# A change to a kernel

A Trainium2 kernel in raw Bass. Each change is traced through the code before it is run; then its result is given, and at the end why.

## The inputs

The reference program's inputs, by name, type and shape:

~~~text
L0_attn_x: float32 [8, 512, 128]
L0_attn_wq: float32 [128, 128]
L0_attn_wk: float32 [128, 128]
L0_attn_wv: float32 [128, 128]
L0_attn_wo: float32 [128, 128]
L0_ffn_Wg: float32 [8, 128]
L0_ffn_W1: float32 [8, 352, 128]
L0_ffn_W2: float32 [8, 128, 352]
L0_ffn_W3: float32 [8, 352, 128]
L1_attn_Wq: float32 [128, 128]
L1_attn_Wk: float32 [128, 128]
L1_attn_Wv: float32 [128, 128]
L1_attn_lambda_params: float32 [4]
L1_attn_g1: float32 [128]
L1_attn_g2: float32 [8]
L1_attn_g3: float32 [128]
L1_attn_W1: float32 [128, 128]
L1_attn_W2: float32 [128, 128]
L1_ffn_router_w: float32 [160, 128]
L1_ffn_expert_bias: float32 [160]
L1_ffn_w_gate: float32 [160, 64, 128]
L1_ffn_w_down: float32 [160, 128, 64]
L1_ffn_w_gate_shared: float32 [64, 128]
L1_ffn_w_down_shared: float32 [128, 64]
~~~

## The kernel

This version passes the check below. Parts that the changes do not touch are left out, as marked.

~~~python
import concourse.bass as bass
from concourse import mybir
from contextlib import ExitStack
import numpy as np
F32 = mybir.dt.float32
BF16 = mybir.dt.bfloat16
I32, U32 = mybir.dt.int32, mybir.dt.uint32
ALU = mybir.AluOpType
ACT = mybir.ActivationFunctionType
AX = mybir.AxisListType
P = 128
D = 128
NB = 8
L = 512
T = L // P
H = 16
HD = D // H
HA = HD + 1
E0, HID0 = 8, 352
U0 = E0 * HID0 // P
E1, INTER = 160, 64
TOPK1 = 8
# ... lines 23 to 25 left out
Q = 4
SG = E1 // Q
MORE_PAGES = L * TOPK1 // P
# ... lines 29 to 32 left out
RX, RY, RG, RS = 3, 3, 4, 5
# ... lines 34 to 36 left out
LAMBDA_INIT = 0.8 - 0.6 * float(np.exp(-0.3 * 0))
SCALE1 = 1.0 / float(np.sqrt(D // 2))
PER_BATCH = dict(
# ... lines 40 to 48 left out
    x_loaded=16, xr_loaded=16, x1_stored=16, xn1T_stored=16, scattered=16 * T * TOPK1,
# ... lines 50 to 52 left out
class Seen:
# ... lines 54 to 56 left out
    def value(self, name, count):
        if self.reg is None:
# ... lines 59 to 66 left out
    def lag(self, name, by):
        c = self.count[name] + 1 - by
        return None if c <= 0 and self.reg is None else (self.sems[name][0], self.value(name, c))
    def bank(self, bank):
        return [self.next(n) for n in list(self.readers.pop(bank, []))]
    def loop(self, reg, first):
        self.reg, self.first, self.entry = reg, first, dict(self.count)
    def loop_end(self, trips):
        for n, (_, per) in self.sems.items():
# ... lines 76 to 83 left out
for t in range(T):
    for at, name in ((0, "qkv0"), (1, "rope"), (3, "qk_T"), (4, "qkT_copy"), (6, "scores_a"), (7, "mask_a"),
                     (9, "scores_b"), (10, "mask_b"), (11, "av"), (12, "o_norm"), (14, "o_T"), (14, "oT_copy")):
        STEPS.setdefault(31 + 13 * t + at, []).append((name, t))
    STEPS[31 + 13 * t + 4].append(("weights", t))
RES = {"res_silu", "res_gate", "res_T", "res_add", "res_norm", "res_r1", "xn1_T", "xn1T_copy", "router1", "probs1",
       "topk1a", "topk1b", "rank", "place_a", "place_b", "place_c", "weights", "scatter"}
# ... lines 91 to 123 stand in the diff
    for s in table.get(u, []):
        name, t = s if isinstance(s, tuple) else (s, 0)
        if kind(name, t) in want:
            yield name, t
def build(nc, a, out):
    ctx, first = ExitStack(), ExitStack()
    with ctx:
# ... lines 131 to 141 left out
        wgs, wds = keep("wgs", [P, INTER]), keep("wds", [INTER, D])
        wqkv1, wf1, wf2 = keep("wqkv1", [P, 3 * D]), keep("wf1", [P, D]), keep("wf2", [P, D])
        g1c, g2r, g3r, lam = keep("g1c", [P, 1]), keep("g2r", [P, HD]), keep("g3r", [P, D]), keep("lam", [P, 4])
        coef, lw = keep("coef", [P, HD]), keep("lw", [P, 4])
        g2w, g2q, g23 = keep("g2w", [P, D]), keep("g2q", [P, HD]), keep("g23", [P, D])
        ident, zero = keep("ident", [P, P]), keep("zero", [P, D])
        neg_half, pause, ppause = keep("neg_half", [P, H]), keep("pause", [P, 1]), keep("ppause", [P, 1])
        r1all, nr1all = keep("r1all", [P, NB, T]), keep("nr1all", [P, NB, T])
        w8all, idxy = keep("w8all", [P, NB, T * TOPK1]), keep("idxy", [P, NB, T * 8], U32)
# ... lines 151 to 155 left out
        before, onesb = sb("before", [P, P], BF16), sb("onesb", [P, P], BF16)
        cosr, sinr = sb("cosr", [P, T, HD]), sb("sinr", [P, T, HD])
        causal, headm, blockd = sb("causal", [P, P]), sb("headm", [P, 4]), sb("blockd", [P, H * HA])
# ... lines 159 to 166 left out
        rA, rB, rr, qk, vaug = sb("rA", [P, 2 * D]), sb("rB", [P, 2 * D]), sb("rr", [P, 2 * D]), sb("qk", [P, 2 * D]), sb("vaug", [P, H, HA])
        qkT, qm, att = sb("qkT", [P, 2 * P]), sb("qm", [P, 4, P]), sb("att", [P, 4, 4 * P])
        attf = att[:].rearrange("p g c -> p (g c)")
        dn, rc, o0, oT = sb("dn", [P, H]), sb("rc", [P, H]), sb("o0", [P, H, HD]), sb("oT", [P, L])
        state, stmp = sb("state", [P, H * HA]), sb("stmp", [P, H * HA])
# ... lines 172 to 175 left out
        w8, terms = sb("w8", [P, T, TOPK1]), sb("terms", [P, TERMS, E1])
# ... lines 177 to 188 left out
        limit, base, scr = sb("limit", [P, E1]), sb("base", [P, E1]), sb("scr", [P, E1])
# ... lines 190 to 193 left out
        xin, xsh = keep("xin", [P, L]), keep("xsh", [P, L])
        xg, xT = keep("xg", [P, RX, Q, D]), keep("xT", [P, 2, Q * P])
        h, hT = keep("h", [P, 2, Q * P]), keep("hT", [P, 2, Q * P])
        ys, y8 = keep("ys", [P, RY, Q, D]), keep("y8", [P, RG, TOPK1, D])
        neg, pos1, v1 = keep("neg", [P, T, 2 * D]), keep("pos1", [P, T, 2 * D]), keep("v1", [P, T, D])
        prod, kv, kvc = keep("prod", [P, 2, HD * D]), keep("kv", [P, 2, HD * HD]), keep("kvc", [P, 2, HD * HD])
        at1, sq, sqg = keep("at1", [P, T * H, HD]), keep("sq", [P, T * H, HD]), keep("sqg", [P, T * H, HD])
        sh2, inv = keep("sh2", [P, T * H]), keep("inv", [P, T * H])
        ms, hms, rt, rsd = (keep(n, [P, T * H + T]) for n in ("ms", "hms", "rt", "rsd"))
        bits = keep("bits", [P, T * H + T], I32)
        a1b, a1T = keep("a1b", [P, T, D]), keep("a1T", [P, L])
        gl = a1T
        s1b, sg = keep("s1b", [P, RS, T, D]), keep("sg", [INTER, L])
        x1f, og = keep("x1f", [P, T, D]), keep("og", [P, T, D])
        acc = wff[:, GZ:GZ + T * D].rearrange("p (t d) -> p t d", t=T)
        rows = dram("rows", (NJ * P, D))
        y_d = dram("y_rows", (NJ * P, D))
        tab_d = dram("tile_table", (2, JB * P), I32)
        x1_d = dram("x1_d", (NB, P, T, D))
        xn1T_d = dram("xn1T_d", (NB, P, L))
        gy = ctx.enter_context(nc.psum_tensor("GY", [P, 2, 512], F32))
        G = [gy[:, 0, :], gy[:, 1, :]]
        ps = {n: ctx.enter_context(nc.psum_tensor(n, [P, 512], F32)) for n in ("B", "V", "ACC", "U", "X0", "X1")}
# ... lines 217 to 222 stand in the diff
        once = {n: ctx.enter_context(nc.semaphore(n)) for n in ("const_ready", "zero_ready", "coef_in", "coef_exp", "neg_ready",
                                                                "tab_ready", "tab_out", "first_done")}
        two = {n: ctx.enter_context(nc.semaphore(n)) for n in STAGE2}
        small = [(wqkv0, "wqkv0"), (wr0, "wr0"), (ident, "ident"), (identb, "identb"), (cosr, "cosr"), (sinr, "sinr"),
                 (causal, "causal"), (headm, "headm"), (blockd, "blockd"), (wo0, "wo0"), (sel0, "sel0"),
                 (wqkv1, "wqkv1"), (wf1, "wf1"), (wf2, "wf2"), (wr1, "wr1"), (bias1, "bias1"), (g1c, "g1c"),
# ... lines 229 to 248 left out
        def _(sp):
            seen = Seen(sems)
            def load(dst, src, name):
                sp.dma_start(dst, src).then_inc(sem[name], 16)
            load(xs[:], x_v[0], "x_loaded")
            load(xr[:], x_v[0], "xr_loaded")
            for t, n in small:
                sp.dma_start(t[:], a[n]).then_inc(loaded["small"], 16)
            for t, n in ((w1_0, "w1_0"), (w3_0, "w3_0"), (w2_0, "w2_0")):
                sp.dma_start(t, a[n]).then_inc(loaded["f0"], 16)
            sp.wait_ge(once["zero_ready"], 1)
            def clear(pages_d, first, n, name):
                sp.dma_start(pages_d.rearrange("(j p) d -> p j d", p=P)[:, bass.ds(first, n), :], zero[:].unsqueeze(1).broadcast_to([P, n, D]))\
                    .then_inc(loaded[name], 16)
            clear(rows, 0, FIRST_PAGES, "zeros")
            sp.dma_start(wgz[:, 0:GZ // 2], a["wgz"][:, 0:GZ // 2]).then_inc(loaded["wg"], 16)
            for t, n in ((wd_1, "wd_1"), (wgs, "wgs"), (wds, "wds")):
                sp.dma_start(t[:], a[n]).then_inc(loaded["w1"], 16)
            def f0(b, units, want, more_x=True):
                if "res" in want:
                    sp.wait_ge(*seen.next("x1_ready"))
# ... lines 270 to 272 left out
                if "pre" in want:
                    sp.wait_ge(*seen.next("xn0_ready"))
                    if more_x:
                        load(xs[:], x_v[b + 2], "x_loaded")
                if "res" in want:
                    sp.wait_ge(*seen.next("xn1T_ready"))
# ... lines 279 to 285 left out
            with sp.Fori(3, NB - 2) as g:
# ... lines 287 to 291 left out
            sp.wait_ge(sem["acc_done"], NB)
            sp.dma_start(wgz[:, GZ // 2:GZ], a["wgz"][:, GZ // 2:GZ]).then_inc(loaded["wg"], 16)
            f0(NB, False, {"res"})
            sp.wait_ge(sem["x1_stored"], 16 * NB)
            sp.wait_ge(sem["xn1T_stored"], 16 * NB)
            sp.wait_ge(once["first_done"], 1)
            rows_v = rows.rearrange("(g p q) d -> g p q d", q=Q, p=P)
# ... lines 299 to 305 stand in the diff
                    sp.wait_ge(two["xt_ps"], n - RX + 1)
                sp.dma_start(xg[:, n % RX, :, :], rows_v[n]).then_inc(two[f"xg{n % RX}"], 16)
            def store_y(n):
                sp.wait_ge(two["y_ready"], n + 1)
                sp.dma_start(y_v[n], ys[:, n % RY, :, :]).then_inc(two[f"yst{n % RY}"], 16)
            def load_end(b):
                if b:
                    sp.wait_ge(two["sg_ps"], b)
                sp.dma_start(xsh[:], xn1T_d[b]).then_inc(two["xsh_loaded"], 16)
            def store_out(b, t0, t1, k):
                sp.wait_ge(two["out_ready"], k)
                sp.dma_start(out_v[b][:, t0:t1, :], og[:, t0:t1, :]).then_inc(two["out_stored"], 16)
                if b + 1 < NB:
                    sp.dma_start(x1f[:], x1_d[b + 1]).then_inc(two["x1f_loaded"], 16)
            load_xin(0)
            sp.wait_ge(once["tab_ready"], 1)
            sp.dma_start(tab_d.rearrange("f (k p) -> p f k", p=P), tabi[:], allow_slow_non_contiguous=True).then_inc(once["tab_out"], 16)
            sp.wait_ge(once["tab_out"], 16)
            sp.dma_start(tabs[:], tab_d.unsqueeze(0)).then_inc(loaded["tab"], 16)
            sp.wait_ge(sem["scattered"], 16 * T * TOPK1 * NB)
            sp.wait_ge(loaded["zeros"], 16 * NB)
# ... lines 327 to 332 stand in the diff
                    load_rows(s + 2)
# ... lines 334 to 353 stand in the diff
            def reuse(bank):
                for s, v in seen.bank(bank):
                    pe.wait_ge(s, v)
            def transposes(bank, src, name):
                for t in range(T):
                    last = nc.tensor.transpose(ps[bank][:, t * P:(t + 1) * P], src(t), ident[:])
                last.then_inc(sem[name], 1)
# ... lines 361 to 365 left out
            def s_router0(t):
                pe.wait_ge(*seen.next("xn0T_ready"))
                reuse("X1")
                for t in range(T):
                    last = nc.tensor.matmul(X1[:, t * E0:(t + 1) * E0], xn0Tn[:, t * P:(t + 1) * P], wr0[:], start=True, stop=True)
                last.then_inc(sem["lg0_ps"], 1)
                seen.readers["X1"] = ["e0_in"]
            def s_cw0_T(t):
# ... lines 374 to 376 left out
                for t in range(T):
                    last = nc.tensor.transpose(xb[0:3 * E0, t * P:(t + 1) * P],
                                               cwp0[:, t, :, :].rearrange("p a e -> p (a e)"), identb[:])
                last.then_inc(sem["cw0T_ps"], 1)
# ... lines 381 to 386 left out
            def s_qk_T(t):
                pe.wait_ge(*seen.next("qk0_ready"))
                reuse("X1")
                nc.tensor.transpose(X1[:, 0:P], qk[:, 0:D], ident[:])
                nc.tensor.transpose(X1[:, P:2 * P], qk[:, D:2 * D], ident[:]).then_inc(sem["qkT0_ps"], 1)
                seen.readers["X1"] = ["qkT0_ready", "qm_ready"]
            def score(g, bank):
                reuse(bank)
                nc.tensor.matmul(ps[bank][:, :], qkT[32 * g:32 * g + 32, P:2 * P], qm[32 * g:32 * g + 32, :, :],
                                 start=True, stop=True).then_inc(sem["sc_ps"], 1)
                seen.readers[bank] = ["at_ready"]
            def s_scores_a(t):
                pe.wait_ge(*seen.next("qkT0_ready"))
                pe.wait_ge(*seen.next("qm_ready"))
                if t:
                    pe.wait_ge(*seen.next("state_ready"))
                    reuse("V")
                    nc.tensor.matmul(V[:, 0:H * HA], qkT[:, 0:P], state[:], start=True, stop=False, skip_group_check=True)
# ... lines 405 to 411 left out
            def score_now(g, bank):
                nc.tensor.matmul(ps[bank][:, :], qkT[32 * g:32 * g + 32, P:2 * P], qm[32 * g:32 * g + 32, :, :],
                                 start=True, stop=True).then_inc(sem["sc_ps"], 1)
                seen.readers[bank] = []
            def s_av(t):
                pe.wait_ge(*seen.next("at_ready", 2))
                reuse("V")
                if t < T - 1:
                    nc.tensor.matmul(X0[:, 0:H * HA], qk[:, D:2 * D], vaug[:].rearrange("p h m -> p (h m)"), start=True, stop=True)
                    seen.readers["X0"] = ["state_read"]
                for h in range(H):
                    last = nc.tensor.matmul(V[:, h * HA:(h + 1) * HA], att[:, h // 4, (h % 4) * P:(h % 4 + 1) * P], vaug[:, h, :],
                                            start=(t == 0 and h == 0), stop=(h == H - 1), skip_group_check=True)
                last.then_inc(sem["av_ps"], 1)
                seen.readers["V"] = ["o0_ready"]
            def s_o_T(t):
                pe.wait_ge(*seen.next("o0_ready"))
                reuse("X1")
                nc.tensor.transpose(X1[:, 0:P], o0[:].rearrange("p h m -> p (h m)"), ident[:]).then_inc(sem["oT_ps"], 1)
# ... lines 431 to 446 left out
            def s_router1(t):
# ... lines 448 to 450 left out
                for t in range(T):
                    bank = (X0, V)[t // 2]
                    last = nc.tensor.matmul(bank[:, (t % 2) * E1:(t % 2 + 1) * E1], xn1Tn[:, t * P:(t + 1) * P], wr1[:],
                                            start=True, stop=True)
                last.then_inc(sem["lg1_ps"], 1)
                seen.readers["X0"], seen.readers["V"] = ["lg1a_ready"], ["lg1b_ready"]
            def s_rank(t):
# ... lines 458 to 465 left out
                for t in range(T):
                    last = nc.tensor.matmul(V[:, 0:E1], onesb[:], chosen[:, t, :], start=(t == 0), stop=(t == T - 1))
                last.then_inc(sem["rank_ps"], 1)
# ... lines 469 to 524 left out
            def turn(n):
# ... lines 526 to 528 left out
                for q in range(Q):
                    last = nc.tensor.transpose(XT[:, q * P:(q + 1) * P], xg[:, n % RX, q, :], ident[:])
                last.then_inc(two["xt_ps"], 1)
            def gate(n):
                if n == SG:
                    pe.wait_ge(loaded["tab"], 16)
                at = columns(0, n, (E1 + E1 // 2 - 2) * INTER) if n >= SG else None
# ... lines 536 to 540 left out
                for q in range(Q):
                    x = xT[:, n % 2, q * P:(q + 1) * P]
                    if n < SG:
                        e = n * Q + q
                        at_e = (e // 2 * 3 + e % 2 * 2) * INTER
                        half = slice(e % 2 * INTER, (e % 2 + 1) * INTER)
                        last = nc.tensor.matmul(HP[half, q // 2 * P:(q // 2 + 1) * P], wgz[:, at_e:at_e + INTER], x, start=True, stop=True)
                    else:
                        last = nc.tensor.matmul(HP[:, q * P:(q + 1) * P], x, wgz[:, bass.ds(at[q], 2 * INTER)], start=True, stop=True)
                last.then_inc(two["gt_ps"], 1)
            def turn_h(n):
# ... lines 552 to 554 left out
                for q in range(Q):
                    last = nc.tensor.transpose(HTP[:, q * P:(q + 1) * P], h[:, n % 2, q * P:(q + 1) * P], ident[:])
                last.then_inc(two["ht_ps"], 1)
            def down_first(n):
# ... lines 559 to 561 left out
                for q in range(Q):
                    e = n * Q + q
                    half = slice(e % 2 * INTER, (e % 2 + 1) * INTER)
                    last = nc.tensor.matmul(gy[:, q % 2, q // 2 * P:(q // 2 + 1) * P], h[half, n % 2, q // 2 * P:(q // 2 + 1) * P],
                                            wd_1[half, e // 2 * D:(e // 2 + 1) * D], start=True, stop=True)
                last.then_inc(two["y_ps"], 1)
            def down(n):
                at = columns(1, n, (E1 // 2 - 1) * D)
                pe.wait_ge(two["ht_ready"], n - SG + 1)
                pe.wait_ge(two["y_ready"], n if n == SG else n - 1)
                for q in range(Q):
                    last = nc.tensor.matmul(gy[:, n % 2, q * P:(q + 1) * P], hT[:, n % 2, q * P:(q + 1) * P],
# ... lines 574 to 596 stand in the diff
                for t in range(T):
                    last = nc.tensor.matmul(A0[:, t * P:(t + 1) * P], gl[:, t * P:(t + 1) * P], wf2[:], start=True, stop=True)
# ... lines 599 to 613 stand in the diff
                    turn(s)
                if 0 <= s - 1 < NG:
                    gate(s - 1)
                if 0 <= s - 2 < SG:
                    down_first(s - 2)
                if SG <= s - 2 < NG:
                    turn_h(s - 2)
                if SG <= s - 3 < NG:
                    down(s - 3)
                for name, b, t in AFTER.get(s, []):
# ... lines 624 to 626 left out
        def _(act):
            seen = Seen(sems)
            def copy(dst, src, after, name):
                if after:
                    act.wait_ge(*seen.next(after))
                nc.scalar.activation(dst, src, ACT.Copy).then_inc(sem[name], 1)
# ... lines 633 to 640 left out
            def s_rope(t):
                act.wait_ge(*seen.next("rope_ready"))
                nc.scalar.activation(qk[:], rr[:], ACT.Relu).then_inc(sem["qk0_ready"], 1)
                copy(vaug[:, :, 0:HD], X0[:, 2 * D:3 * D].rearrange("p (h m) -> p h m", h=H), None, "v0_ready")
# ... lines 645 to 651 left out
            def s_res_silu(t):
                act.wait_ge(*seen.next("acc_done"))
                nc.scalar.activation(gT[:], ACC[:, :], ACT.Silu).then_inc(sem["gT0_ready"], 1)
# ... lines 655 to 661 left out
            steps = {n[2:]: f for n, f in locals().items() if n.startswith("s_")}
# ... lines 663 to 666 left out
            def f0(b, units, want):
                for s in range(4 * U0):
                    u, part = divmod(s, 4)
                    if units and part == 1:
# ... lines 671 to 673 left out
                        nc.scalar.activation(hs[:, u % 2, :], G[u % 2][:, :], ACT.Silu).then_inc(sem["silu_ready"], 1)
# ... lines 675 to 681 left out
            def copy_x(n):
# ... lines 683 to 685 left out
                nc.scalar.activation(xT[:, n % 2, :], XT[:, :], ACT.Copy).then_inc(two["xt_ready"], 1)
            def silu(n):
# ... lines 688 to 693 left out
                nc.scalar.activation(h[:, n % 2, 0:w], HP[:, 0:w], ACT.Silu).then_inc(two["h_ready"], 1)
            def copy_h(n):
# ... lines 696 to 698 left out
                nc.scalar.activation(hT[:, n % 2, :], HTP[:, :], ACT.Copy).then_inc(two["ht_ready"], 1)
            def copy_y(n):
                act.wait_ge(two["y_ps"], n + 1)
                if n >= RY:
                    act.wait_ge(two[f"yst{n % RY}"], 16 * (n // RY))
                if n < SG:
                    nc.scalar.activation(ys[:, n % RY, :, :].rearrange("p (a b) d -> p b a d", b=2),
                                         gy[:, :, 0:2 * D].rearrange("p b (a d) -> p b a d", d=D), ACT.Copy).then_inc(two["y_ready"], 1)
                else:
# ... lines 708 to 720 stand in the diff
                nc.scalar.activation(neg[:], neg[:], ACT.Exp, scale=-1.0).then_inc(two["ex_ready"], 1)
            def d_a_T(b, t):
                act.wait_ge(two["aT_ps"], b + 1)
                nc.scalar.activation(a1T[:], A0[:, :], ACT.Copy).then_inc(two["aT_ready"], 1)
            def d_up(b, t):
                act.wait_ge(two["h1_ps"], b + 1)
                nc.scalar.activation(gl[:], A1[:, :], ACT.Gelu).then_inc(two["gl_ready"], 1)
            def d_shared_up(b, t):
                act.wait_ge(two["sg_ps"], b + 1)
                nc.scalar.activation(sg[:], A2[0:INTER, :], ACT.Silu).then_inc(two["sg_ready"], 1)
# ... lines 731 to 739 stand in the diff
                    copy_x(s)
                if 0 <= s - 1 < NG:
                    silu(s - 1)
                if SG <= s - 2 < NG:
                    copy_h(s - 2)
                if 0 <= s - 2 < SG:
                    copy_y(s - 2)
                if SG <= s - 3 < NG:
                    copy_y(s - 3)
                for name, b, t in AFTER.get(s, []):
# ... lines 750 to 752 left out
        def _(pool):
# ... lines 754 to 768 left out
            def s_scatter(t):
                pool.wait_ge(*seen.next("idx_ready"))
                waited("pool_link")
                for t in range(T):
                    for k in range(TOPK1):
                        pool.indirect_dma_start(rows, bass.IndirectOffsetOnAxis(ap=idx[:, t * 8 + k:t * 8 + k + 1], axis=0), xn1[:, t, :], None)\
                            .then_inc(sem["scattered"], 16)
            steps = {n[2:]: f for n, f in locals().items() if n.startswith("s_")}
# ... lines 777 to 789 left out
            for b in range(NB):
                groups = GATHER0 + GSTEP * b
                for r in range(RY):
                    pool.wait_ge(two[f"yst{r}"], 16 * len(range(r, groups, RY)))
                for t in range(T):
                    i = b * T + t
                    if i >= RG:
                        pool.wait_ge(two["y8_used"], i - RG + 1)
                    for k in range(TOPK1):
                        pool.indirect_dma_start(y8[:, i % RG, k, :], None, y_d[0:groups * Q * P, :], bass.IndirectOffsetOnAxis(
                            ap=idxy[:, b, t * 8 + k:t * 8 + k + 1], axis=0)).then_inc(two[f"gath{i % RG}"], 16)
        @block.vector
        def _(dve):
            seen = Seen(sems)
            LK = ["dve_link"]
            def link(ins):
                seen.next(LK[0])
                ins.then_inc(sem[LK[0]], 1)
                return ins
# ... lines 809 to 814 left out
            def ask(ins, name="rsq"):
                ins.then_inc(sem[name + "_in"], 1)
# ... lines 817 to 827 left out
            def norm_take(src, dst, name):
                take()
                for t in range(T):
                    last = nc.vector.tensor_scalar(dst[:, t, :], src[:, t, :], mv[:, t, 0:1], rs[:, t:t + 1], ALU.subtract, ALU.mult)
                last.then_inc(sem[name], 1)
# ... lines 833 to 845 left out
            def s_exp0(t):
# ... lines 847 to 850 left out
                nc.vector.tensor_tensor(l0[:], lgt, mx0[:].unsqueeze(2).broadcast_to([P, T, E0]), ALU.subtract).then_inc(sem["e0_in"], 1)
# ... lines 852 to 889 left out
            def s_qkT_copy(t):
                dve.wait_ge(*seen.next("qkT0_ready"))
                nc.vector.tensor_tensor(qm[:], qkT[:, 0:P].unsqueeze(1).broadcast_to([P, 4, P]),
                                        headm[:].unsqueeze(2).broadcast_to([P, 4, P]), ALU.mult).then_inc(sem["qm_ready"], 1)
            def mask(g):
                dve.wait_ge(*seen.next("sc_ps"))
                nc.vector.tensor_tensor(att[:, g, :].rearrange("p (r i) -> p r i", r=4),
                                        (X0, X1)[g % 2][:, :].rearrange("p (r i) -> p r i", r=4),
                                        causal[:].unsqueeze(1).broadcast_to([P, 4, P]), ALU.mult).then_inc(sem["at_ready"], 1)
# ... lines 899 to 904 left out
            def s_o_norm(t):
# ... lines 906 to 910 left out
                if t < T - 1:
                    nc.vector.tensor_tensor(stmp[:], X0[:, 0:H * HA], blockd[:], ALU.mult).then_inc(sem["state_read"], 1)
# ... lines 913 to 943 left out
            def s_probs1(t):
                dve.wait_ge(*seen.next("lg1_ps"))
                for i, (bank, done_) in enumerate(((X0, "lg1a_ready"), (V, "lg1b_ready"))):
                    nc.vector.tensor_tensor(place[:, 2 * i:2 * i + 2, :], bank[:, 0:2 * E1].rearrange("p (t e) -> p t e", t=2),
                                            bias1[:].unsqueeze(1).broadcast_to([P, 2, E1]), ALU.add).then_inc(sem[done_], 1)
# ... lines 949 to 988 left out
            def s_place_b(t):
# ... lines 990 to 997 left out
                for i, (bank, done_) in enumerate(((X0, "ranka_read"), (X1, "rankb_read"))):
                    nc.vector.tensor_tensor(place[:, 2 * i:2 * i + 2, :], bank[:, 0:2 * E1].rearrange("p (t e) -> p t e", t=2),
                                            base[:].unsqueeze(1).broadcast_to([P, 2, E1]), ALU.add).then_inc(sem[done_], 1)
# ... lines 1001 to 1042 left out
            steps = {n[2:]: f for n, f in locals().items() if n.startswith("s_")}
# ... lines 1044 to 1087 left out
            link(nc.vector.tensor_scalar(wqkv1[:], wqkv1[:], g1c[:, 0:1], None, ALU.mult))
            dve.wait_ge(once["coef_in"], 2)
            link(nc.vector.tensor_tensor(g2q[:], g2r[:], g2r[:], ALU.mult))
            link(nc.vector.tensor_copy(g2w[:].rearrange("p (h d) -> p h d", h=H), g2r[:].unsqueeze(1).broadcast_to([P, H, HD])))
# ... lines 1092 to 1098 left out
            link(nc.vector.tensor_scalar(coef[:, HD // 2:HD], coef[:, HD // 2:HD], lw[:, 1:2], None, ALU.mult))
# ... lines 1100 to 1103 left out
            link(nc.vector.tensor_scalar(nr1all[:], r1all[:], -1.0, None, ALU.mult))
# ... lines 1105 to 1112 left out
            nc.vector.tensor_scalar(tabi[:, 0, :], hj[:], float(INTER), None, ALU.mult).then_inc(once["tab_ready"], 1)
            dve.wait_ge(once["tab_ready"], 1)
            nc.vector.memset(pause[:], 0.0).then_inc(once["first_done"], 1)
            made = [0]
            def mark(ins):
                made[0] += 1
                ins.then_inc(two["mix_link"], 1)
                return made[0]
            def until(k):
                dve.wait_ge(two["mix_link"], k)
            def d_mix(b, t):
                if t == 0:
                    dve.wait_ge(two["ex_ready"], b + 1)
                    k = mark(nc.vector.scalar_tensor_tensor(pos1[:], neg[:], -1.0, pos1[:], ALU.add, ALU.add))
# ... lines 1127 to 1134 stand in the diff
                    until(k - 1 + u % 2)
                    mark(nc.vector.tensor_reduce(kv[:, u % 2, :], prod[:, u % 2, :].rearrange("p (e h) -> p e h", h=H), AX.X, ALU.add))
# ... lines 1137 to 1153 stand in the diff
            def d_rms(b, t):
                n = T * H
                gq = g2q[:].unsqueeze(1).broadcast_to([P, n, HD])
                k = mark(nc.vector.tensor_tensor(sq[:], at1[:], at1[:], ALU.mult))
                until(k)
                k = mark(nc.vector.tensor_reduce(ms[:, 0:n], sq[:], AX.X, ALU.add))
                kg = mark(nc.vector.tensor_tensor(sqg[:], sq[:], gq, ALU.mult))
                until(k)
                k = mark(nc.vector.tensor_scalar(ms[:, 0:n], ms[:, 0:n], 1.0 / HD, RMS_EPS, ALU.mult, ALU.add))
                until(kg)
                mark(nc.vector.tensor_reduce(sh2[:], sqg[:], AX.X, ALU.add))
                until(k)
                k = mark(nc.vector.reciprocal(inv[:], ms[:, 0:n]))
                until(k)
                k = mark(nc.vector.tensor_tensor(sh2[:], sh2[:], inv[:], ALU.mult))
                until(k)
                k = mark(nc.vector.tensor_reduce(ms[:, n:n + T], sh2[:].rearrange("p (t h) -> p t h", t=T), AX.X, ALU.add))
                until(k)
                k = mark(nc.vector.tensor_scalar(ms[:, n:n + T], ms[:, n:n + T], 1.0 / D, RMS_EPS, ALU.mult, ALU.add))
                until(k)
                mark(nc.vector.tensor_scalar(hms[:], ms[:], -0.5, None, ALU.mult))
                k = mark(nc.vector.tensor_scalar(bits[:], ms[:].bitcast(I32), 1, None, ALU.arith_shift_right))
                until(k)
                k = mark(nc.vector.tensor_scalar(rsd[:].bitcast(I32), bits[:], -1.0, 1597463007.0, ALU.mult, ALU.add))
                for _ in range(3):
                    until(k)
                    k = mark(nc.vector.tensor_tensor(rt[:], rsd[:], rsd[:], ALU.mult))
                    until(k)
                    k = mark(nc.vector.tensor_tensor(rt[:], rt[:], hms[:], ALU.mult))
                    until(k)
                    k = mark(nc.vector.scalar_tensor_tensor(rsd[:], rt[:], 1.5, rsd[:], ALU.add, ALU.mult))
                until(k)
                for u in range(T):
                    mark(nc.vector.scalar_tensor_tensor(sqg[:, u * H:(u + 1) * H, :].rearrange("p h d -> p (h d)"), g23[:],
                                                        rsd[:, n + u:n + u + 1], g2w[:], ALU.mult, ALU.add))
                k = mark(nc.vector.tensor_tensor(sq[:], at1[:], rsd[:, 0:n].unsqueeze(2).broadcast_to([P, n, HD]), ALU.mult))
                if b:
                    dve.wait_ge(two["s1_ready"], b)
# ... lines 1192 to 1232 stand in the diff
                    if name in steps2:
                        steps2[name](b, t)
def kernel(**inputs):
    import numpy as _np
    import concourse.bacc as _bacc
    from concourse import mybir as _mybir
    from concourse.bass_utils import run_bass_kernel_spmd as _run
    i = {k: _np.asarray(v) for k, v in inputs.items()}
    f4 = _np.float32
    import ml_dtypes
# ... lines 1243 to 1248 stand in the diff
    freqs = (_np.arange(L, dtype=f4)[:, None] * inv_freq[None, :]).astype(f4)
    cos, sin = _np.cos(freqs.astype(_np.float64)), _np.sin(freqs.astype(_np.float64))
    cosr = _np.repeat(cos, 2, axis=1)
    sinr = _np.stack([-sin, sin], axis=-1).reshape(L, HD)
    pos = _np.arange(P)
    sel0 = _np.tile((_np.arange(U0 * P)[None, :] // HID0 == _np.arange(E0)[:, None]), (3, 1))
    wgt = i["L1_ffn_w_gate"].reshape(-1, D).T.reshape(P, E1 // 2, 2, INTER)
    wgz = _np.zeros((P, E1 // 2, 3, INTER), dtype=f4)
    wgz[:, :, 0, :], wgz[:, :, 2, :] = wgt[:, :, 0, :], wgt[:, :, 1, :]
    given = {
        "x": i["L0_attn_x"].reshape(NB * L, D),
        "wqkv0": _np.concatenate([i["L0_attn_wq"], i["L0_attn_wk"], i["L0_attn_wv"]], axis=1),
        "wo0": i["L0_attn_wo"],
        "wr0": i["L0_ffn_Wg"].T,
# ... lines 1263 to 1269 stand in the diff
        "bias1": rows(i["L1_ffn_expert_bias"]),
        "g1c": i["L1_attn_g1"].reshape(P, 1),
        "g2r": rows(i["L1_attn_g2"]),
        "g3r": rows(i["L1_attn_g3"]),
        "lam": rows(i["L1_attn_lambda_params"]),
        "wgz": wgz.reshape(P, GZ),
        "wd_1": tiles(i["L1_ffn_w_down"].transpose(0, 2, 1).reshape(-1, D), E1 // 2).reshape(P, -1),
        "wgs": i["L1_ffn_w_gate_shared"].T,
        "wds": i["L1_ffn_w_down_shared"].T,
        "ident": _np.eye(P, dtype=f4),
        "identb": _np.eye(P, dtype=bf),
        "cosr": cosr.astype(f4).reshape(T, P, HD).transpose(1, 0, 2),
        "sinr": sinr.astype(f4).reshape(T, P, HD).transpose(1, 0, 2),
        "causal": (pos[:, None] <= pos[None, :]).astype(f4),
        "headm": ((pos[:, None] // HD) % 4 == _np.arange(4)[None, :]).astype(f4),
        "blockd": (pos[:, None] // HD == _np.arange(H * HA)[None, :] // HA).astype(f4),
        "sel0": sel0.astype(bf),
        "before": (pos[:, None] < pos[None, :]).astype(bf),
        "onesb": _np.ones((P, P), dtype=bf),
        "jcol": (E1 + _np.arange(JB)[None, :] * P + pos[:, None]).astype(f4),
# ... lines 1290 to 1292 left out
    for name, v in given.items():
        v = _np.ascontiguousarray(v)
# ... lines 1295 to 1299 left out
    return r.results[0]["out_dram"].reshape(NB, L, D)
~~~

## The check

Each version is built for the chip and then run in the instruction-level simulator with its race detector on. The run must end, and the outputs must be finite and agree with the reference within bounds. A version can fail by a data race, a semaphore race, a deadlock, NaN or inf, wrong values, a read of memory that it has not written, or a refusal by the build. The simulator fills memory that was never written with NaN and refuses most reads of bytes that still belong to an earlier tile.

## Change 1, to the kernel above

~~~diff
--- before.py
+++ after.py
@@ -91,33 +91,54 @@
 GZ = E1 // 2 * 3 * INTER
 STAGE2 = (
     "xg0", "xg1", "xg2", "xt_ps", "xt_ready", "gt_ps", "h_ready", "ht_ps", "ht_ready", "y_ps", "y_ready", "yst0", "yst1", "yst2",
-    "xin_loaded", "qkv_ps", "elu_ready", "ex_ready", "a_ready", "aT_ps", "aT_ready", "h1_ps", "gl_ready", "o1_ps", "s1_ready",
-    "xsh_loaded", "sg_ps", "sg_ready", "sh_ps", "gath0", "gath1", "gath2", "gath3", "y8_used", "acc_ready", "g_ready",
+    "xin_loaded", "qkv_ps", "elu_ready", "ex_ready", "mixed", "a_ready", "aT_ps", "aT_ready", "h1_ps", "gl_ready", "o1_ps", "s1_ready",
+    "xsh_loaded", "sg_ps", "sg_ready", "sh_ps", "gath0", "gath1", "gath2", "gath3", "w_ready", "y8_used", "acc_ready", "g_ready",
     "x1f_loaded", "out_ready", "out_stored", "mix_link")
 LEAD = 4
+ENDS = ((0, T // 2), (T // 2, T - 1), (T - 1, T))
 GATHER0 = FIRST_PAGES // Q
 GSTEP = MORE_PAGES // Q
 PERIOD0 = GATHER0 + 2
-LAST_SLOT = PERIOD0 + GSTEP * NB
-def attention(b, base, tail):
-    AFTER.setdefault(base, []).append(("qkv", b, 0))
+LAST_SLOT = PERIOD0 + GSTEP * NB + 4
+AFTER = {}
+def plan(slot, *items):
+    AFTER.setdefault(slot, []).extend(items)
+def front(b, slot):
     for t in range(T):
-        AFTER.setdefault(base + t, []).append(("elu", b, t))
-    AFTER[base + T - 1].append(("exp", b, 0))
-    AFTER.setdefault(base + T, []).extend([("mix", b, 0), ("mix", b, 2), ("rms", b, 0)])
+        plan(slot + t, ("qkv", b, t), ("elu", b, t))
+    plan(slot + T - 1, ("exp", b, 0))
+def tail(b, slot):
     for i, name in enumerate(("a_T", "up", "down")):
-        AFTER.setdefault(tail[i], []).append((name, b, 0))
-AFTER = {}
-attention(0, -5, (-1, -1, -1))
+        plan(slot + i, (name, b, 0))
+front(0, -5)
+plan(-1, ("mix", 0, 0), ("mix", 0, 2), ("rms", 0, 0))
 for b in range(1, LEAD):
-    attention(b, 16 * b - 15, (16 * b - 2, 16 * b - 1, 16 * b))
+    front(b, 16 * b - 14)
+    plan(16 * b - 10, ("mix", b, 0), ("s1", b - 1, 0), ("mix", b, 2), ("rms", b, 0))
+    tail(b - 1, 17 * b - 9)
+tail(LEAD - 1, PERIOD0 + 3)
 for b in range(NB):
     base = PERIOD0 + GSTEP * b
-    if b + LEAD < NB:
-        attention(b + LEAD, base, (base + 7,) * 3)
-    AFTER.setdefault(base + 5, []).append(("shared_up", b, 0))
-    AFTER.setdefault(base + 6, []).append(("shared_down", b, 0))
-    AFTER.setdefault(base + 7, []).append(("end", b, 0))
+    more = b + LEAD < NB
+    if more:
+        front(b + LEAD, base)
+        plan(base + 4, ("mix", b + LEAD, 0))
+    if b:
+        plan(base + 4, ("finish", b - 1, 0))
+    if b <= NB - LEAD:
+        plan(base + 4, ("s1", b + LEAD - 1, 0))
+    plan(base + 3, ("shared_up", b, 0))
+    plan(base + 4, ("shared_down", b, 0))
+    plan(base + 5, ("weigh", b, 0))
+    if more:
+        plan(base + 5, ("mix", b + LEAD, 2))
+    plan(base + 7, ("weigh", b, 1))
+    if more:
+        plan(base + 8, ("rms", b + LEAD, 0))
+        tail(b + LEAD, base + 11 if b + LEAD + 1 < NB else base + 10)
+    plan(base + 9, ("weigh", b, 2))
+    plan(base + 10, ("weigh", b, 3), ("end", b, 0))
+plan(LAST_SLOT - 1, ("finish", NB - 1, 0))
 def kind(name, t):
     return "res" if name in RES else "pre"
 def beside(table, u, want):
@@ -217,6 +238,8 @@
         B, V = ps["B"], ps["V"]
         ACC, U, X0, X1 = ps["ACC"], ps["U"], ps["X0"], ps["X1"]
         XT, HP, HTP, A0, A1, A2 = X0, B, V, U, ACC, X1
+        def ending(b, t):
+            return A2 if b < NB - 1 or t < T // 2 else (A0, A1)[t % 2]
         sems = {n: (ctx.enter_context(nc.semaphore(n)), LINKS.get(n, per)) for n, per in PER_BATCH.items()}
         sem = {n: s for n, (s, _) in sems.items()}
         loaded = {n: ctx.enter_context(nc.semaphore(f"{n}_loaded")) for n in ("small", "f0", "wg", "w1", "zeros", "tab")}
@@ -299,7 +322,7 @@
             y_v = y_d.rearrange("(g p q) d -> g p q d", q=Q, p=P)
             def load_xin(b):
                 if b:
-                    sp.wait_ge(two["qkv_ps"], b)
+                    sp.wait_ge(two["qkv_ps"], T * b)
                 sp.dma_start(xin[:], xn1T_d[b]).then_inc(two["xin_loaded"], 16)
             def load_rows(n):
                 if n >= RX:
@@ -327,6 +350,7 @@
             load_rows(0)
             load_rows(1)
             load_end(0)
+            load_xin(1)
             sp.dma_start(x1f[:], x1_d[0]).then_inc(two["x1f_loaded"], 16)
             for s in range(LAST_SLOT):
                 if s + 2 < NG:
@@ -334,20 +358,18 @@
                 if 0 <= s - 4 < NG:
                     store_y(s - 4)
                 for name, b, t in AFTER.get(s - 1, []):
-                    if name == "qkv" and b + 1 < NB:
+                    if name == "exp" and b + 1 < NB:
                         load_xin(b + 1)
                     if name == "shared_up" and b + 1 < NB:
                         load_end(b + 1)
-                if s == 0:
-                    load_xin(1)
                 b = (s - PERIOD0) // GSTEP
-                if s >= PERIOD0 + GSTEP and (s - PERIOD0) % GSTEP == 4:
+                if s >= PERIOD0 + GSTEP and (s - PERIOD0) % GSTEP == 5 and b < NB:
                     store_out(b - 1, 0, T, b)
-            for t in range(T):
-                store_out(NB - 1, t, t + 1, NB + t)
+            for k, (t0, t1) in enumerate(ENDS):
+                store_out(NB - 1, t0, t1, NB + k)
             for r in range(RY):
                 sp.wait_ge(two[f"yst{r}"], 16 * len(range(r, NG, RY)))
-            sp.wait_ge(two["out_stored"], 16 * (NB - 1 + T))
+            sp.wait_ge(two["out_stored"], 16 * (NB - 1 + len(ENDS)))
         @block.tensor
         def _(pe):
             seen = Seen(sems)
@@ -574,23 +596,24 @@
                                             wd_1[:, bass.ds(at[q], D)], start=True, stop=True)
                 last.then_inc(two["y_ps"], 1)
             def d_qkv(b, t):
-                pe.wait_ge(two["xin_loaded"], 16 * (b + 1))
-                if b:
-                    pe.wait_ge(two["s1_ready"], b)
-                if b > LEAD:
-                    pe.wait_ge(two["acc_ready"], b - LEAD)
-                for t in range(T):
-                    nc.tensor.matmul((A0, A1)[t // 2][:, t % 2 * 2 * D:(t % 2 + 1) * 2 * D], xin[:, t * P:(t + 1) * P],
-                                     wqkv1[:, 0:2 * D], start=True, stop=True)
-                    last = nc.tensor.matmul(A2[:, t * D:(t + 1) * D], xin[:, t * P:(t + 1) * P], wqkv1[:, 2 * D:3 * D], start=True, stop=True)
-                last.then_inc(two["qkv_ps"], 1)
+                if t == 0:
+                    pe.wait_ge(two["xin_loaded"], 16 * (b + 1))
+                if t == 0 and b >= 2:
+                    pe.wait_ge(two["s1_ready"], b - 1)
+                if t >= 2:
+                    pe.wait_ge(two["elu_ready"], T * b + t - 1)
+                nc.tensor.matmul((A0, A1)[t % 2][:, 0:3 * D], xin[:, t * P:(t + 1) * P], wqkv1[:], start=True, stop=True)\
+                    .then_inc(two["qkv_ps"], 1)
             def d_a_T(b, t):
                 pe.wait_ge(two["a_ready"], b + 1)
+                if b + 1 < NB:
+                    pe.wait_ge(two["elu_ready"], T * (b + 1) + 3)
                 for t in range(T):
                     last = nc.tensor.transpose(A0[:, t * P:(t + 1) * P], a1b[:, t, :], ident[:])
                 last.then_inc(two["aT_ps"], 1)
             def d_up(b, t):
                 pe.wait_ge(two["aT_ready"], b + 1)
+                pe.wait_ge(two["elu_ready"], T * min(b + 2, NB))
                 nc.tensor.matmul(A1[:, :], wf1[:], a1T[:], start=True, stop=True).then_inc(two["h1_ps"], 1)
             def d_down(b, t):
                 pe.wait_ge(two["gl_ready"], b + 1)
@@ -599,15 +622,25 @@
                 last.then_inc(two["o1_ps"], 1)
             def d_shared_up(b, t):
                 pe.wait_ge(two["xsh_loaded"], 16 * (b + 1))
-                pe.wait_ge(two["ex_ready"], min(b + LEAD + 1, NB))
                 if b:
-                    pe.wait_ge(two["acc_ready"], b)
+                    pe.wait_ge(two["g_ready"], b)
                 nc.tensor.matmul(A2[0:INTER, :], wgs[:], xsh[:], start=True, stop=True).then_inc(two["sg_ps"], 1)
             def d_shared_down(b, t):
                 pe.wait_ge(two["sg_ready"], b + 1)
-                for t in range(T):
-                    last = nc.tensor.matmul(A2[:, t * P:(t + 1) * P], sg[0:INTER, t * P:(t + 1) * P], wds[:], start=True, stop=True)
+                if b == NB - 1:
+                    pe.wait_ge(two["s1_ready"], NB)
+                for t in range(T):
+                    bank = ending(b, t)
+                    last = nc.tensor.matmul(bank[:, t * P:(t + 1) * P], sg[0:INTER, t * P:(t + 1) * P], wds[:],
+                                            start=(t == 0 or bank is not A2), stop=False, skip_group_check=True)
                 last.then_inc(two["sh_ps"], 1)
+            def d_weigh(b, t):
+                i = b * T + t
+                pe.wait_ge(two["w_ready"], i + 1)
+                for k in range(TOPK1):
+                    last = nc.tensor.matmul(ending(b, t)[:, t * D:(t + 1) * D], ident[:], y8[:, i % RG, k, :], start=False, stop=(k == TOPK1 - 1),
+                                            skip_group_check=True)
+                last.then_inc(two["y8_used"], 1)
             steps2 = {n[2:]: f for n, f in locals().items() if n.startswith("d_")}
             for s in range(min(AFTER), LAST_SLOT):
                 if 0 <= s < NG:
@@ -708,13 +741,13 @@
                     nc.scalar.activation(ys[:, n % RY, :, :], gy[:, n % 2, :].rearrange("p (q d) -> p q d", q=Q), ACT.Copy)\
                         .then_inc(two["y_ready"], 1)
             def d_elu(b, t):
-                act.wait_ge(two["qkv_ps"], b + 1)
-                if b and t == 0:
-                    act.wait_ge(two["a_ready"], b)
-                qk_t = (A0, A1)[t // 2][:, t % 2 * 2 * D:(t % 2 + 1) * 2 * D]
+                act.wait_ge(two["qkv_ps"], T * b + t + 1)
+                if b:
+                    act.wait_ge(two["mixed"], T // 2 * (b - 1) + t // 2 + 1)
+                qk_t = (A0, A1)[t % 2][:, 0:2 * D]
                 nc.scalar.activation(neg[:, t, :], qk_t, ACT.Relu, scale=nr1all[:, b, t:t + 1])
                 nc.scalar.activation(pos1[:, t, :], qk_t, ACT.Relu, scale=r1all[:, b, t:t + 1])
-                nc.scalar.activation(v1[:, t, :], A2[:, t * D:(t + 1) * D], ACT.Copy, scale=r1all[:, b, t:t + 1])\
+                nc.scalar.activation(v1[:, t, :], (A0, A1)[t % 2][:, 2 * D:3 * D], ACT.Copy, scale=r1all[:, b, t:t + 1])\
                     .then_inc(two["elu_ready"], 1)
             def d_exp(b, t):
                 act.wait_ge(two["elu_ready"], (b + 1) * T)
@@ -731,9 +764,14 @@
             def d_end(b, t):
                 if b:
                     act.wait_ge(two["out_stored"], 16 * b)
-                for k, (t0, t1) in enumerate(((0, T),) if b < NB - 1 else ((t, t + 1) for t in range(T))):
-                    act.wait_ge(two["acc_ready"], b + k + 1)
-                    nc.scalar.activation(og[:, t0:t1, :], acc[:, t0:t1, :], ACT.Silu).then_inc(two["g_ready"], 1)
+                if b < NB - 1:
+                    act.wait_ge(two["y8_used"], (b + 1) * T)
+                    nc.scalar.activation(og[:], A2[:, :].rearrange("p (t d) -> p t d", t=T), ACT.Silu).then_inc(two["g_ready"], 1)
+                    return
+                for t0, t1 in ENDS:
+                    act.wait_ge(two["y8_used"], b * T + t1)
+                    nc.scalar.activation(og[:, t0:t1, :], ending(b, t0)[:, t0 * D:t1 * D].rearrange("p (t d) -> p t d", d=D), ACT.Silu)\
+                        .then_inc(two["g_ready"], 1)
             steps2 = {n[2:]: f for n, f in locals().items() if n.startswith("d_")}
             for s in range(min(AFTER), LAST_SLOT):
                 if 0 <= s < NG:
@@ -1127,8 +1165,8 @@
                     until(k)
                 pair = (t, t + 1)
                 for u in pair:
-                    kb = pos1[:, u, D:2 * D].rearrange("p (h e) -> p e h", h=H).unsqueeze(2).broadcast_to([P, HD, HD, H])
-                    vb = v1[:, u, :].rearrange("p (h d) -> p d h", h=H).unsqueeze(1).broadcast_to([P, HD, HD, H])
+                    kb = pos1[:, u, D:2 * D].rearrange("p (e h) -> p e h", h=H).unsqueeze(2).broadcast_to([P, HD, HD, H])
+                    vb = v1[:, u, :].rearrange("p (d h) -> p d h", h=H).unsqueeze(1).broadcast_to([P, HD, HD, H])
                     mark(nc.vector.tensor_tensor(prod[:, u % 2, :].rearrange("p (e d h) -> p e d h", e=HD, d=HD), kb, vb, ALU.mult))
                 k = made[0]
                 for u in pair:
@@ -1137,17 +1175,23 @@
                 k = made[0]
                 for u in pair:
                     until(k - 1 + u % 2)
-                    mark(nc.vector.tensor_tensor(kvc[:, u % 2, :].rearrange("p (e d) -> p e d", e=HD), kv[:, u % 2, :].rearrange("p (e d) -> p e d", e=HD),
+                    mark(nc.vector.tensor_tensor(kvc[:, u % 2, :].rearrange("p (d e) -> p e d", e=HD), kv[:, u % 2, :].rearrange("p (e d) -> p e d", e=HD),
                                                  coef[:].unsqueeze(2).broadcast_to([P, HD, HD]), ALU.mult))
                 k = made[0]
                 for u in pair:
                     until(k - 1 + u % 2)
                     qb = pos1[:, u, 0:D].rearrange("p (h e) -> p h e", h=H).unsqueeze(2).broadcast_to([P, H, HD, HD])
-                    kb = kvc[:, u % 2, :].rearrange("p (e d) -> p d e", e=HD).unsqueeze(1).broadcast_to([P, H, HD, HD])
-                    mark(nc.vector.tensor_tensor(prod[:, u % 2, :].rearrange("p (h d e) -> p h d e", h=H, d=HD), qb, kb, ALU.mult))
-                k = made[0]
+                    kb = kvc[:, u % 2, :].rearrange("p (d e) -> p d e", e=HD).unsqueeze(1).broadcast_to([P, H, HD, HD])
+                    ins = nc.vector.tensor_tensor(prod[:, u % 2, :].rearrange("p (h d e) -> p h d e", h=H, d=HD), qb, kb, ALU.mult)
+                    if u == t:
+                        mark(ins)
+                    else:
+                        ins.then_inc(two["mixed"], 1)
                 for u in pair:
-                    until(k - 1 + u % 2)
+                    if u == t:
+                        until(made[0])
+                    else:
+                        dve.wait_ge(two["mixed"], T // 2 * b + t // 2 + 1)
                     mark(nc.vector.tensor_reduce(at1[:, u * H:(u + 1) * H, :].rearrange("p h d -> p (h d)"),
                                                  prod[:, u % 2, :].rearrange("p (c e) -> p c e", e=HD), AX.X, ALU.add))
                 until(made[0])
@@ -1192,41 +1236,31 @@
                 until(k)
                 nc.vector.tensor_tensor(a1b[:].rearrange("p t d -> p (t d)"), sq[:].rearrange("p h d -> p (h d)"),
                                         sqg[:].rearrange("p h d -> p (h d)"), ALU.mult).then_inc(two["a_ready"], 1)
-            def d_down(b, t):
+            def d_s1(b, t):
                 dve.wait_ge(two["a_ready"], b + 1)
                 dve.wait_ge(two["o1_ps"], b + 1)
                 nc.vector.tensor_tensor(s1b[:, b % RS, :, :], a1b[:], A0[:, :].rearrange("p (t d) -> p t d", t=T), ALU.add)\
                     .then_inc(two["s1_ready"], 1)
+            def d_weigh(b, t):
+                i = b * T + t
+                y = y8[:, i % RG, :, :]
+                dve.wait_ge(two[f"gath{i % RG}"], 16 * TOPK1 * (i // RG + 1))
+                nc.vector.tensor_tensor(y, y, w8all[:, b, t * TOPK1:(t + 1) * TOPK1].unsqueeze(2).broadcast_to([P, TOPK1, D]), ALU.mult)\
+                    .then_inc(two["w_ready"], 1)
             def finish(b, t0, t1, k):
                 dve.wait_ge(two["g_ready"], k)
                 o = og[:, t0:t1, :]
                 k = mark(nc.vector.tensor_tensor(o, o, s1b[:, b % RS, t0:t1, :], ALU.mult))
                 until(k)
                 nc.vector.tensor_tensor(o, o, x1f[:, t0:t1, :], ALU.add).then_inc(two["out_ready"], 1)
-            def d_end(b, t):
-                last = b == NB - 1
-                dve.wait_ge(two["sh_ps"], b + 1)
+            def d_finish(b, t):
                 dve.wait_ge(two["s1_ready"], b + 1)
                 dve.wait_ge(two["x1f_loaded"], 16 * (b + 1))
-                for t in range(T):
-                    i = b * T + t
-                    y = y8[:, i % RG, :, :]
-                    dve.wait_ge(two[f"gath{i % RG}"], 16 * TOPK1 * (i // RG + 1))
-                    k = mark(nc.vector.tensor_tensor(y, y, w8all[:, b, t * TOPK1:(t + 1) * TOPK1].unsqueeze(2).broadcast_to([P, TOPK1, D]), ALU.mult))
-                    until(k)
-                    if b and t == 0:
-                        dve.wait_ge(two["g_ready"], b)
-                    nc.vector.tensor_reduce(acc[:, t, :], y.rearrange("p k d -> p d k"), AX.X, ALU.add).then_inc(two["y8_used"], 1)
-                    dve.wait_ge(two["y8_used"], i + 1)
-                    ins = nc.vector.tensor_tensor(acc[:, t, :], acc[:, t, :], A2[:, t * D:(t + 1) * D], ALU.add)
-                    if last or t == T - 1:
-                        ins.then_inc(two["acc_ready"], 1)
-                    else:
-                        mark(ins)
-                    if last:
-                        finish(b, t, t + 1, NB + t)
-                if not last:
+                if b < NB - 1:
                     finish(b, 0, T, b + 1)
+                else:
+                    for k, (t0, t1) in enumerate(ENDS):
+                        finish(b, t0, t1, NB + k)
             steps2 = {n[2:]: f for n, f in locals().items() if n.startswith("d_")}
             for s in range(min(AFTER), LAST_SLOT):
                 for name, b, t in AFTER.get(s, []):
@@ -1243,6 +1277,8 @@
     bf = ml_dtypes.bfloat16
     def tiles(w, n):
         return w.reshape(n, P, D).transpose(1, 0, 2)
+    def by_dim(w):
+        return w.reshape(H, HD, D).transpose(1, 0, 2).reshape(D, D)
     def rows(v):
         return _np.broadcast_to(v.reshape(1, -1), (P, v.size))
     inv_freq = (f4(1.0) / _np.power(f4(10000.0), _np.arange(0, HD, 2, dtype=f4) / f4(HD), dtype=f4)).astype(f4)
@@ -1263,7 +1299,7 @@
         "w1_0": i["L0_ffn_W1"].reshape(-1, D).T,
         "w3_0": i["L0_ffn_W3"].reshape(-1, D).T,
         "w2_0": tiles(i["L0_ffn_W2"].transpose(0, 2, 1).reshape(-1, D), U0),
-        "wqkv1": _np.concatenate([i["L1_attn_Wq"], i["L1_attn_Wk"], i["L1_attn_Wv"]], axis=0).T,
+        "wqkv1": _np.concatenate([i["L1_attn_Wq"], by_dim(i["L1_attn_Wk"]), by_dim(i["L1_attn_Wv"])], axis=0).T,
         "wf1": i["L1_attn_W1"].T,
         "wf2": i["L1_attn_W2"].T,
         "wr1": i["L1_ffn_router_w"].T,
~~~

### Trace

1. Hunks in order.
 - Schedule: `front`, `tail`, `plan`, `LAST_SLOT` + 4, `ENDS`; new semaphores `mixed`, `w_ready`.
 - `ending(b, t)`: bank A2 (X1), or A0/A1 for the last batch.
 - SP: `load_xin` waits `T * b`, is issued after `exp`, and `load_xin(1)` precedes the loop; `store_out` moves to phase 5, with three final pieces.
 - PE: `d_qkv` one matmul per t into A0/A1; new waits in `d_a_T`, `d_up`, `d_shared_up`; `d_shared_down` opens an accumulation; `d_weigh` adds y8 through `ident`.
 - ACT: `d_elu` per t with `mixed`; `d_end` reads PSUM.
 - DVE: k and v layouts in `d_mix`, `kvc` order, `mixed`; `d_s1`, `d_weigh`, `d_finish`.
 - Host: `by_dim` permutes the rows of Wk and Wv.

2. Plan. T=4 and GSTEP=8. `front(0, -5)` takes slots -5..-2, with mix and rms at -1. Front 1 takes slots 2..5, the slot-6 list is mix(1,0), s1(0), mix(1,2), rms(1), and tail 0 takes 8, 9, 10. Does DVE block for ever at s1(0) in slot 6? It waits `o1_ps` 1, made by PE in slot 10. PE's a_T(0) needs `a_ready` 1 (rms at -1) and `elu_ready` 7 (ACT slot 4); up(0) needs 8 (slot 5). ACT's elu(1,t) needs `mixed` 1 or 2, both from slot -1. None needs DVE beyond s1(0), so it ends.

3. Middle trip, period b=1, base. DVE at base+4 runs mix(5,0), finish(0), s1(4). s1(4) needs down(4), PE slot base+5. PE on the way needs `a_ready` 5 (rms(4) at DVE slot base), `elu_ready` 24 and `sg_ready` 2. `d_shared_up` waits `g_ready` 1 from end(0) at base+2, which needs weigh(0,3) at base+2. In base+3, a_T(4) stands before qkv(5,3) and asks only for 4*5+3 = 23, elu(5,2) of base+2. This closes. Last trip: end(7) falls at base+10 and finish(7) at `LAST_SLOT - 1`, which is base+11.

4. Bank A0/A1 reuse. qkv(b,2) waits 4b+1, so elu(b,0) has read A0; qkv(b,3) waits 4b+2. qkv(b,0) for b>=2 waits `s1_ready` b-1, the last reader of A0. For b=1 there is no such wait: can it overwrite A0 under elu(0,2)? ACT's `d_exp` waits `elu_ready` 4 before `copy_x(0)`, and qkv(1,0) in slot 2 follows `gate(0)`, which consumes that copy. The wait inside `gate` is left out, so it is not relied on further. a_T(7) waits `a_ready` 8, and `d_rms` waits `s1_ready` 7 before writing `a1b`, so s1(6) has read A0.

5. Accumulation in A2. `shared_down` uses start only at t=0; the Trainium skill's PSUM page says this clears the bits of the bank over the written quadrants, so t=1..3 overwrite and the eight `weigh` matmuls add. For b=7, t=2 opens A0 and t=3 opens A1, each with start true, after `s1_ready` 8; A1's gelu read precedes down(7) by `gl_ready`. The column slices `t * D` agree in shared_down, weigh and end.

6. y8 and counts. DVE multiplies in place and raises `w_ready` i+1; PE reads and raises `y8_used`; pool waits `i - RG + 1`. The order write, read, refill holds. `out_ready` reaches 7+3=10; SP waits 1..7, then 8, 9, 10; `out_stored` ends at 160. `g_ready` also reaches 10, matching `NB + k`.

7. `mixed`. Two per batch. `elu(b,t)` waits `T // 2 * (b - 1) + t // 2 + 1`; for b=1, t=3 that is 2, from mix(0,2). The final product of u=t+1 carries it; the u=t product precedes it on VectorE, a strict FIFO queue by the Trainium skill's TensorE page. FIFO issue alone is not a completion claim; still, the increment is on the later compute instruction of the same engine, and `norm_take` signals only its last instruction in the same way. The reduce waits are `made[0]` for u=t and `T // 2 * b + t // 2 + 1` for u=t+1, both right.

8. Layout of k and v. `by_dim` reshapes to (H, HD, D) and swaps, so row d*H+h holds head h, dim d. `"p (e h) -> p e h"` and `"p (d h) -> p d h"` read exactly that. `prod` is written as (e d h), and the reduce over h gives kv at flat 8e+d. Correct so far.

9. `kvc`. Before: `kvc` and `kv` both viewed (e d) as [e, d], and the reader took `"p (e d) -> p d e"`, so kb[d, e] = kv[e, d]*coef[e]. After: does the write transpose? The output view is `"p (d e) -> p d e"` and the input view `"p (e d) -> p e d"`. Names do not link operands; instructions pair indices by position. Output (i, j) lies at flat 8i+j, input (i, j) at flat 8i+j, and coef takes i. So kvc[8i+j] = kv[e=i, d=j]*coef[i]: nothing is transposed.

10. Reader: `"p (d e) -> p d e"` then `.unsqueeze(1)`, so kb[d, e] = kvc[8d+e] = kv[e=d, d=e]*coef[d]. Example: kb[0,1] should be kv[1,0]*coef[1], but is kv flat 1, kv[e=0,d=1]*coef[0]. An output view with axes ordered (e, d) over a (d e) layout would be needed, and no other line transposes. q stays (h e), as its unpermuted Wq gives.

11. Effect. at1[h,d] becomes the sum over e of q[h,e]*kv[d,e]*coef[d], the transposed matrix with the lambda weight on the output dim. kv is a product of k and v, not symmetric. The later RMS norm keeps the magnitude of order one, so the error goes through a1b and s1b into every output of the second layer. All reads are of written, finite bytes.

12. Weighing. The schedule, banks and semaphores close on the printed lines; the untransposed `kvc` is certain on every schedule and gives finite but wrong outputs. The forecast is a run that ends and fails the comparison with the reference.

Verdict before the run: it gives wrong values (chance of passing: 4 in 100).

### Result

The version passed the check. It also gave the right result on a Trainium2 chip.

## Why change 1 passed

A near version failed with a data race:

~~~text
PsumBankConflict: PSUM bank conflict (core 0): PE WRITE(X1) and the earlier Activation READ(X1) both use PSUM bank 7, partitions 0-31, and nothing orders them: the earlier instruction is Activation instruction #873 and engine PE is only synchronized with Activation instructions through #872.
Prior Instruction I-10626 : ACT Activation wait:S[y8_used]>=30 out=[dt.float32@og_set:[[512, 128], [1, 256]]] in=[dt.float32@X1_set:[[512, 128], [1, 256]], 0, 1, 0] func=ActivationFunctionType.Silu  update:S[g_ready]++1
[cut]
~~~

From that version to this one (the hunks that bear on the fault; 2 others are left out):

~~~diff
--- before.py
+++ after.py
@@ -96,4 +96,5 @@
     "x1f_loaded", "out_ready", "out_stored", "mix_link")
 LEAD = 4
+ENDS = ((0, T // 2), (T // 2, T - 1), (T - 1, T))
 GATHER0 = FIRST_PAGES // Q
 GSTEP = MORE_PAGES // Q
@@ -238,4 +239,6 @@
         ACC, U, X0, X1 = ps["ACC"], ps["U"], ps["X0"], ps["X1"]
         XT, HP, HTP, A0, A1, A2 = X0, B, V, U, ACC, X1
+        def ending(b, t):
+            return A2 if b < NB - 1 or t < T // 2 else (A0, A1)[t % 2]
         sems = {n: (ctx.enter_context(nc.semaphore(n)), LINKS.get(n, per)) for n, per in PER_BATCH.items()}
         sem = {n: s for n, (s, _) in sems.items()}
@@ -625,6 +628,10 @@
             def d_shared_down(b, t):
                 pe.wait_ge(two["sg_ready"], b + 1)
-                for t in range(T):
-                    last = nc.tensor.matmul(A2[:, t * P:(t + 1) * P], sg[0:INTER, t * P:(t + 1) * P], wds[:], start=True, stop=True)
+                if b == NB - 1:
+                    pe.wait_ge(two["s1_ready"], NB)
+                for t in range(T):
+                    bank = ending(b, t)
+                    last = nc.tensor.matmul(bank[:, t * P:(t + 1) * P], sg[0:INTER, t * P:(t + 1) * P], wds[:],
+                                            start=(t == 0 or bank is not A2), stop=False, skip_group_check=True)
                 last.then_inc(two["sh_ps"], 1)
             def d_weigh(b, t):
@@ -632,5 +639,5 @@
                 pe.wait_ge(two["w_ready"], i + 1)
                 for k in range(TOPK1):
-                    last = nc.tensor.matmul(A2[:, t * D:(t + 1) * D], ident[:], y8[:, i % RG, k, :], start=False, stop=(k == TOPK1 - 1),
+                    last = nc.tensor.matmul(ending(b, t)[:, t * D:(t + 1) * D], ident[:], y8[:, i % RG, k, :], start=False, stop=(k == TOPK1 - 1),
                                             skip_group_check=True)
                 last.then_inc(two["y8_used"], 1)
@@ -762,7 +769,7 @@
                     nc.scalar.activation(og[:], A2[:, :].rearrange("p (t d) -> p t d", t=T), ACT.Silu).then_inc(two["g_ready"], 1)
                     return
-                for t in (0, T // 2):
-                    act.wait_ge(two["y8_used"], b * T + t + T // 2)
-                    nc.scalar.activation(og[:, t:t + T // 2, :], A2[:, t * D:(t + T // 2) * D].rearrange("p (t d) -> p t d", d=D), ACT.Silu)\
+                for t0, t1 in ENDS:
+                    act.wait_ge(two["y8_used"], b * T + t1)
+                    nc.scalar.activation(og[:, t0:t1, :], ending(b, t0)[:, t0 * D:t1 * D].rearrange("p (t d) -> p t d", d=D), ACT.Silu)\
                         .then_inc(two["g_ready"], 1)
             steps2 = {n[2:]: f for n, f in locals().items() if n.startswith("d_")}
~~~

The easiest place to break is the last batch, where `d_end` applies Silu in pieces while PE is still adding expert rows. The near version kept every piece in A2. Its first Silu waits for `y8_used` 7*4+2 = 30 and reads 256 columns of X1, exactly the printed Activation. The same count leaves PE free to run the weigh for t=2 (likely the pair; the PE instruction is cut) into another column slice of that bank. The rule is in the message, bank 7 with nothing ordering the two, and in the Trainium skill's PSUM page: disjoint columns of one bank and quadrant still collide, so the chip would be at risk too (not run).

`return A2 if b < NB - 1 or t < T // 2 else (A0, A1)[t % 2]` puts t=2 in A0 and t=3 in A1. `ENDS` makes ACT read A2 at 30, A0 at 31 and A1 at 32, each when no weigh for that bank remains. The wait for `s1_ready` at `NB` protects A0's earlier reader.

`start=(t == 0 or bank is not A2)` also matters: by that page each start clears the bits of the whole bank, so the near version's start at every t would let later weighs overwrite shared sums.

The trace in hindsight. Step 9 is wrong. It says the output view is `"p (d e) -> p d e"`; the printed line is `kvc[:, u % 2, :].rearrange("p (d e) -> p e d", e=HD)`. The misquoted pattern was never checked against the diff. With the real one, output index [e, d] lies at flat 8d+e, so kvc[8d+e] = kv[e, d]*coef[e]. The reader `"p (d e) -> p d e"` then gives kb[d, e] = kv[e, d]*coef[e], the same value as before the change. Step 10's example, kb[0,1], is kv[1,0]*coef[1], as it should be. Steps 10 to 12 fall with it; the passing version has no such fault.

Step 5 checked the start flags and slices, yet never asked what PE writes while `d_end` reads an early piece. `act.wait_ge(two["y8_used"], b * T + t1)` beside `ending(b, t)` shows that danger and its closure.

To carry over. When a PSUM result is drained in pieces while PE still accumulates, check that each piece read has no later write left in its whole bank, not only its columns, that nothing orders after the read. When a rearranged view decides the verdict, copy its pattern from the diff and compute one flat index.
